# A change to a kernel

A Trainium2 kernel in raw Bass. Each change is traced through the code before it is run; then its result is given, and at the end why.

## The inputs

From the reference program:

~~~python
kernel_name = 'mk_gnn_resnorm_d2_gnn_r32_dc1c50'
~~~

The reference program's inputs, by name, type and shape:

~~~text
x: float32 [3125, 64]
src: int32 [103125]
dst: int32 [103125]
edge_type_32: int32 [103125]
L0_gnn_W: float32 [64, 64]
L0_gnn_b: float32 [64]
L1_gnn_basis: float32 [30, 64, 64]
L1_gnn_coeff: float32 [32, 30]
L1_gnn_self_weight: float32 [64, 64]
L1_gnn_bias: float32 [64]
~~~

## The kernel

This version passes the check below. Parts that the changes do not touch are left out, as marked.

~~~python
from contextlib import ExitStack
import concourse.bass as bass
from concourse import mybir
N, D, E, R, B = 3125, 64, 103125, 32, 30
LO, HI = 125, 25
P = 128
J = 4
GE = J * P
NG = -(-E // GE)
C = -(-NG // P)
GP = C * P
NPAIR = NG // 2
NQUAD = NG // 4
ONE = LO
W = 18
KW = W * HI
ND = N + 19
Q2 = 2
KW2 = Q2 * LO
ROUND = 12582912.0
FAR = -1048576.0
EPS = 1e-5
TOPVAL = 1024.0
TINY = 1e-30
RW = (R + 1) * D
KEYS, LOS, KEY2, ROWS = range(4)
def build(nc, x, src, dst, typ, w, b, basis, coeff, selfw, bias, out):
    fp32, i32 = mybir.dt.float32, mybir.dt.int32
    fp16 = mybir.dt.float16
    ALU, ACT, AX = mybir.AluOpType, mybir.ActivationFunctionType, mybir.AxisListType
    ctx = ExitStack()
    with ctx:
        def sb(name, shape, dt):
            return ctx.enter_context(nc.sbuf_tensor(name, shape, dt))
        def sem(name):
            return ctx.enter_context(nc.semaphore(name))
        rel_dram = nc.dram_tensor("rel_dram", (R, D, D), fp32, kind="Internal").ap()
        count_dram = nc.dram_tensor("count_dram", (HI, N), fp16, kind="Internal").ap()
        deg_dram = nc.dram_tensor("deg_dram", (N,), fp32, kind="Internal").ap()
        table = nc.dram_tensor("table", (N * R, D), fp32, kind="Internal").ap()
        adj = sb("adj", [P, HI, ND], fp16)
        adj_flat = adj[:, :, :].rearrange("p h n -> p (h n)")
        def inside(first_hi, words, dt=fp32):
            start = first_hi * ND
            return adj_flat[:, start:start + 2 * words].bitcast(dt)
        TM = C * GE
        TAIL = 12
        def tm(n, dt=fp32):
            start = 18 * ND + n * 2 * TM
            return adj_flat[:, start:start + 2 * TM].bitcast(dt)
        raw = [tm(n, i32) for n in range(3)]
        srcF, dstF, typF, hiF, keyF, key2F = (tm(n) for n in range(3, 9))
        eid = adj_flat[:, 18 * ND + 9 * 2 * TM:18 * ND + 9 * 2 * TM + 2 * GE].bitcast(fp32)
        basis_sb = inside(12, D * D)
        rel_sb = inside(15, D * D)
        oh2 = inside(0, 2 * J * KW2).rearrange("p (s j k) -> p s j k", s=2, j=J)
        got = inside(13, 4 * J * D).rearrange("p (s j d) -> p s j d", s=4, j=J)
        acc = inside(4, (HI + Q2) * D)
        y = inside(7, HI * D).rearrange("p (h d) -> p h d", h=HI)
        iota_2 = inside(9, KW2)
        y2 = inside(10, HI * D).rearrange("p (h d) -> p h d", h=HI)
        u0 = sb("u0", [P, 2 * RW], fp16)
        split1 = u0[:, 0:HI * 2 * D].rearrange("p (h d) -> p h d", h=HI)
        xT = u0[0:D, 0:2 * J * P * 2].bitcast(fp32).rearrange("p (s n) -> p s n", s=2)
        rel16 = u0[:, :].rearrange("p (k n) -> p k n", k=2)
        u1 = sb("u1", [P, 4 * J * GP], fp16)
        split2 = u1[:, 0:HI * 2 * D].rearrange("p (h d) -> p h d", h=HI)
        keys = u1[:, 0:2 * J * GP].bitcast(fp32).rearrange("p (j g) -> p j g", j=J)
        los = u1[:, 2 * J * GP:4 * J * GP].bitcast(fp32).rearrange("p (j g) -> p j g", j=J)
        head = u1[:, 0:2 * (2 * D + B + R)].bitcast(fp32)
        wt, wsb = head[0:D, 0:D], head[0:D, D:2 * D]
        cfsb, cft = head[0:R, 2 * D:2 * D + B], head[0:B, 2 * D + B:]
        key2 = sb("key2", [P, J, GP], fp32)
        rows = sb("rows", [P, J, GP], fp32)
        prop = sb("prop", [P, HI, D], fp32)
        xs = sb("xs", [P, HI, D], fp32)
        u2 = sb("u2", [P, 2 * J * (KW + P)], fp16)
        relF = u2[:, 0:2 * RW].bitcast(fp32)
        ohk = u2[:, 0:2 * J * KW].rearrange("p (s j k) -> p s j k", s=2, j=J)
        ohl = u2[:, 2 * J * KW:].rearrange("p (s j k) -> p s j k", s=2, j=J)
        stage = u2[:, 0:4 * 2 * 512].bitcast(fp32).rearrange("p (s n) -> p s n", s=4)
        iota_k = sb("iota_k", [P, KW], fp16)
        ident = sb("ident", [P, P], fp32)
        bvec = sb("bvec", [P, D], fp32)
        biasvec = sb("biasvec", [P, D], fp32)
        sm = sb("sm", [P, 6], fp32)
        sm2 = sb("sm2", [P, 6], fp32)
        tabl = sb("tabl", [D, GP], i32)
# ... lines 89 to 91 left out
        dinv = sb("dinv", [P, HI], fp32)
        dinv2 = sb("dinv2", [P, HI], fp32)
        rind = sb("rind", [P, HI], fp32)
        deg = sb("deg", [P, HI], fp32)
        u3 = sb("u3", [P, 7 * D], fp32)
        tmp = u3[:, 0:3 * D].rearrange("p (n d) -> p n d", n=3)
        x1 = u3[:, 3 * D:5 * D].rearrange("p (s d) -> p s d", s=2)
        x16 = u3[:, 5 * D:7 * D].bitcast(fp16).rearrange("p (s k d) -> p s k d", s=2, k=2)
        away4 = u0[:, 0:4 * J * LO].rearrange("p (s j k) -> p s j k", s=4, j=J)
        x1T = u2[:, 4 * 2 * 512:4 * 2 * 512 + 2 * P].rearrange("p (s n) -> p s n", s=2)
        ident16 = sb("ident16", [P, P], fp16)
        onesrow = sb("onesrow", [1, P], fp32)
        top = sb("top", [P, 2], fp32)
        one_top = sb("one_top", [1, 4], fp32)
        scales = sb("scales", [P, 4], fp32)
        dinv_s = sb("dinv_s", [P, HI], fp32)
        stats = sb("stats", [P, 6], fp32)
        mv = sb("mv", [P, 2], fp32)
        rstd = sb("rstd", [P, 2], fp32)
        idx = sb("idx", [P, 4, J], i32)
        count_part = split1[:, :, 0:HI]
        degp = u2[:, 0:2 * HI].bitcast(fp32)
        degh = u2[0:HI, 2 * HI:2 * HI + 2 * LO].bitcast(fp32)
        mean = inside(6, 2 * HI)[:, 0:HI]
        var = inside(6, 2 * HI)[:, HI:]
        epsv = sb("epsv", [P, 1], fp32)
        ps = ctx.enter_context(nc.psum_tensor("ps", [P, 8, 512], fp32))
# ... lines 119 to 121 left out
        s_x, s_small, s_basis, s_self, s_rel, s_relw, s_bias = (sem(n) for n in ("s_x", "s_small", "s_basis", "s_self", "s_rel", "s_relw", "s_bias"))
        s_c0, s_ident, s_const, s_eid = (sem(n) for n in ("s_c0", "s_ident", "s_const", "s_eid"))
        s_head, s_wt, s_relps, s_relsb, s_xT, s_xTs, s_xw, s_xws = (sem(n) for n in ("s_head", "s_wt", "s_relps", "s_relsb", "s_xT", "s_xTs", "s_xw", "s_xws"))
        d_step = sem("d_step")
        s_keysF, s_keyT, s_keysb, s_rowT, s_rows, s_zero = (sem(n) for n in ("s_keysF", "s_keyT", "s_keysb", "s_rowT", "s_rows", "s_zero"))
        key_ready, win_done, win_free = (sem(n) for n in ("key_ready", "win_done", "win_free"))
        s_deg, s_prop, s_hop, s_hopfree, s_split2, s_var, s_std = (sem(n) for n in ("s_deg", "s_prop", "s_hop", "s_hopfree", "s_split2", "s_var", "s_std"))
        s_x1, s_x1ps, s_x1T, s_y, s_ysb, s_selfps, s_selfsb = (sem(n) for n in ("s_x1", "s_x1ps", "s_x1T", "s_y", "s_ysb", "s_selfps", "s_selfsb"))
        s_yout = [sem(f"s_yout{i}") for i in range(4)]
        s_adjfree, s_accz, slot_taken = sem("s_adjfree"), sem("s_accz"), sem("slot_taken")
        oh2_ready, msg_done, msg_free, idx_ready = (sem(n) for n in ("oh2_ready", "msg_done", "msg_free", "idx_ready"))
        s_got = [sem(f"s_got{i}") for i in range(4)]
        s_cnt, s_degp, lo_ready, s_away, s_lo1 = (sem(n) for n in ("s_cnt", "s_degp", "lo_ready", "s_away", "s_lo1"))
        s_id16, s_rel16, s_top, s_topT, s_onetop, s_scale = (sem(n) for n in ("s_id16", "s_rel16", "s_top", "s_topT", "s_onetop", "s_scale"))
        s_fv, s_fs, s_fin, s_out = sem("s_fv"), sem("s_fs"), sem("s_fin"), sem("s_out")
        block = ctx.enter_context(nc.Block())
        FULL = E // GE
        TOP = FULL - P
        LAST = E - FULL * GE
        @block.sync
        def _(sp):
            sp.wait_ge(s_pad, 3)
            for a, r, s in ((dst, raw[1], s_dst), (src, raw[0], s_src), (typ, raw[2], s_typ)):
                v = r.rearrange("p (c e) -> p c e", c=C)
                sp.dma_start(v[:, 0, :], a[0:P * GE].rearrange("(p e) -> p e", p=P)).then_inc(s, 16)
                sp.dma_start(v[0:TOP, 1, :], a[P * GE:FULL * GE].rearrange("(p e) -> p e", e=GE)).then_inc(s, 16)
                sp.dma_start(v[TOP:TOP + 1, 1, 0:LAST], a[FULL * GE:E].rearrange("(p e) -> p e", p=1)).then_inc(s, 16)
            sp.wait_ge(s_relsb, 8)
            sp.dma_start(rel_dram.rearrange("r i o -> r (i o)"), rel_sb[0:R, :]).then_inc(s_relw, 16)
            sp.wait_ge(s_relw, 16)
            sp.wait_ge(s_prop, 1)
            sp.dma_start(count_dram[None, :, :], adj[ONE:ONE + 1, :, 0:N]).then_inc(s_cnt, 16)
            sp.wait_ge(s_cnt, 16)
            sp.dma_start(count_part[0:LO], count_dram.rearrange("h (p m) -> p h m", p=LO)).then_inc(s_cnt, 16)
            sp.wait_ge(s_degp, 1)
            sp.dma_start(deg_dram.rearrange("(p m) -> p m", p=LO), degp[0:LO, :]).then_inc(s_cnt, 16)
            sp.wait_ge(s_cnt, 48)
            sp.dma_start(degh, deg_dram.rearrange("(h l) -> h l", l=LO)).then_inc(s_cnt, 16)
            sp.wait_ge(s_deg, 1)
            for half in (relF[0:D], relF[D:2 * D]):
                sp.dma_start(half[:, 0:R * D].rearrange("i (r o) -> i r o", r=R), rel_dram.rearrange("r i o -> i r o")).then_inc(s_rel, 16)
                sp.dma_start(half[:, R * D:(R + 1) * D], selfw).then_inc(s_rel, 16)
            tv = table.rearrange("(n r) d -> n (r d)", r=R)
            for q in range(HI):
                for c in range(4):
                    sp.wait_ge(s_ysb, 4 * q + c + 1)
                    sp.dma_start(tv[q * LO:(q + 1) * LO, c * 512:(c + 1) * 512], stage[0:LO, c, :]).then_inc(s_yout[c], 16)
            sp.wait_ge(s_fin, 1)
            sp.dma_start(out.rearrange("(h l) d -> l h d", l=LO), y[0:LO, :, :]).then_inc(s_out, 16)
            sp.wait_ge(s_out, 16)
        @block.gpsimd
        def _(pool):
            pool.memset(raw[0], 0).then_inc(s_pad, 1)
            pool.memset(raw[1], N - 1).then_inc(s_pad, 1)
            pool.memset(raw[2], 0).then_inc(s_pad, 1)
            pool.memset(ident[:], 0.0).then_inc(s_c0, 1)
            pool.wait_ge(s_c0, 1)
            pool.affine_select(out=ident[:], in_=ident[:], compare_op=ALU.not_equal, fill=1.0, base=0,
                               pattern=[[-1, P]], channel_multiplier=1).then_inc(s_ident, 1)
            pool.iota(eid, [[1, GE]], base=P * GE - E, channel_multiplier=GE,
                      allow_small_or_imprecise_dtypes=True).then_inc(s_eid, 1)
            pool.iota(iota_k[:], [[1, KW]], base=0, channel_multiplier=0, allow_small_or_imprecise_dtypes=True).then_inc(s_const, 1)
            pool.memset(onesrow[:], 1.0).then_inc(s_c0, 1)
            pool.memset(ohl, 0.0).then_inc(s_c0, 1)
            pool.wait_ge(s_c0, 3)
            pool.memset(ohl[:, :, :, ONE:ONE + 1], 1.0).then_inc(s_lo1, 1)
            pool.nop().then_inc(s_const, 1)
            pool.memset(epsv[:], EPS).then_inc(s_const, 1)
            pool.memset(inside(0, TAIL * ND // 2), 0.0).then_inc(s_zero, 1)
            pool.wait_ge(s_keyT, 8)
            pool.wait_ge(s_relw, 16)
            pool.memset(inside(TAIL, 5 * ND // 2), 0.0).then_inc(s_zero, 1)
            pool.wait_ge(s_rows, 1)
            m2 = pool.value_load(passes[0:1, 1:2], min_val=1, max_val=N)
            for c in range(4):
                pool.wait_ge(s_yout[c], 16 * HI)
            pool.iota(iota_2, [[1, KW2]], base=0, channel_multiplier=0, allow_small_or_imprecise_dtypes=True).then_inc(s_const, 1)
            with pool.Fori(0, m2) as v:
                def gather(g, s):
                    pool.wait_ge(idx_ready, v * NG + g + 1)
                    pool.sem_inc(slot_taken, 1)
                    for j in range(J):
                        pool.indirect_dma_start(got[:, s, j, :], None, table,
                                                bass.IndirectOffsetOnAxis(ap=idx[:, s, j:j + 1], axis=0)).then_inc(s_got[s], 16)
                with pool.Fori(0, NQUAD) as i:
                    for s in range(4):
                        gather(i * 4 + s, s)
                for s in range(2):
                    gather(NQUAD * 4 + s, s)
        @block.scalar
        def _(act):
            act.dma_start(wsb, w).then_inc(s_small, 16)
            act.dma_start(cfsb, coeff).then_inc(s_small, 16)
            act.dma_start(xs[0:LO, :, :], x.rearrange("(h l) d -> l h d", l=LO)).then_inc(s_x, 16)
            act.dma_start(basis_sb[0:B, :], basis.rearrange("b i o -> b (i o)")).then_inc(s_basis, 16)
            act.dma_start(bvec[:], b[None, :].to_broadcast([P, D])).then_inc(s_bias, 16)
            act.dma_start(biasvec[:], bias[None, :].to_broadcast([P, D])).then_inc(s_bias, 16)
            act.wait_ge(s_head, 2)
            act.copy(wt, ps[0:D, 0, 0:D]).then_inc(s_wt, 1)
            act.copy(cft, ps[0:B, 1, 0:R]).then_inc(s_wt, 1)
            for k in range(8):
                act.wait_ge(s_relps, k + 1)
                act.copy(rel_sb[0:R, k * 512:(k + 1) * 512], ps[0:R, 2 + k % 2, :]).then_inc(s_relsb, 1)
            for k in range(7):
                n = min(4, HI - 4 * k)
                act.wait_ge(s_xT, k + 1)
                if k >= 2:
                    act.wait_ge(s_xw, k - 1)
                act.copy(xT[:, k % 2, 0:n * LO], ps[0:D, 4 + k % 2, 0:n * LO]).then_inc(s_xTs, 1)
                act.wait_ge(s_xw, k + 1)
                act.copy(prop[0:LO, 4 * k:4 * k + n, :], ps[0:LO, 6 + k % 2, 0:n * D].rearrange("p (n d) -> p n d", n=n)).then_inc(s_xws, 1)
            act.wait_ge(s_rows, 1)
# ... lines 234 to 238 left out
            with act.Fori(0, m1) as v:
                def distance(g, s):
                    act.wait_ge(lo_ready, v * NG + g + 1)
                    for j in range(J):
                        last = act.activation(away4[:, s, j, :], iota_k[:, 0:LO], ACT.Abs, bias=los[:, j, bass.ds(g, 1)])
                    last.then_inc(s_away, 1)
                def one_hot(g, s):
                    act.wait_ge(s_away, v * NG + g + 1)
                    act.wait_ge(win_done, v * NG + g + 1)
                    act.activation(ohl[:, s % 2, :, 0:LO], away4[:, s, :, :], ACT.Relu, scale=-1.0, bias=1.0).then_inc(lo_ready, 1)
                distance(0, 0)
                with act.Fori(0, NQUAD) as i:
                    for s in range(4):
# ... lines 252 to 256 left out
            act.wait_ge(s_var, 1)
            act.wait_ge(s_const, 3)
            act.activation(dinv[:], deg[:], ACT.Sqrt).then_inc(s_std, 1)
            for q in range(HI):
                act.wait_ge(s_var, q + 2)
                act.activation(rstd[0:LO, q % 2:q % 2 + 1], mv[0:LO, 1:2], ACT.Sqrt, bias=epsv[0:LO, :]).then_inc(s_std, 1)
                act.wait_ge(s_x1ps, q + 1)
                act.copy(x1T[:, q % 2, 0:LO], ps16[:, 0:LO]).then_inc(s_x1T, 1)
                for c in range(4):
                    act.wait_ge(s_y, 4 * q + c + 1)
                    if q >= 1:
                        act.wait_ge(s_yout[c], 16 * q)
# ... lines 269 to 272 left out
                def number(g, s):
                    act.wait_ge(msg_done, v * NG + g + 1)
                    act.copy(idx[:, s, :], rows[:, :, bass.ds(g, 1)].rearrange("p j o -> p (j o)")).then_inc(idx_ready, 1)
                with act.Fori(0, NQUAD) as i:
                    for s in range(4):
                        number(i * 4 + s, s)
                for s in range(2):
                    number(NQUAD * 4 + s, s)
            act.wait_ge(s_fv, 1)
            act.activation(var[0:LO, :], var[0:LO, :], ACT.Sqrt, bias=epsv[0:LO, :], scale=1.0 / D).then_inc(s_fs, 1)
        @block.tensor
        def _(pe):
            pe.wait_ge(s_ident, 1)
# ... lines 286 to 291 left out
                if k >= 2:
                    pe.wait_ge(s_relsb, k - 1)
                pe.matmul(ps[0:R, 2 + k % 2, :], cft, basis_sb[0:B, k * 512:(k + 1) * 512], start=True, stop=True).then_inc(s_relps, 1)
            pe.wait_ge(s_x, 16)
            def x_transpose(k):
                n = min(4, HI - 4 * k)
                if k >= 2:
                    pe.wait_ge(s_xTs, k - 1)
                for m in range(n):
                    last = pe.transpose(ps[0:D, 4 + k % 2, m * LO:(m + 1) * LO], xs[0:LO, 4 * k + m, :], ident[0:LO, 0:LO])
                last.then_inc(s_xT, 1)
            x_transpose(0)
            for k in range(7):
                if k < 6:
                    x_transpose(k + 1)
# ... lines 307 to 310 left out
                for m in range(n):
                    last = pe.matmul(ps[0:LO, 6 + k % 2, m * D:(m + 1) * D], xT[:, k % 2, m * LO:(m + 1) * LO], wt, start=True, stop=True)
                last.then_inc(s_xw, 1)
            pe.wait_ge(s_xws, 7)
            def greatest(k):
                pe.wait_ge(s_top, k + 1)
                pe.transpose(ps[0:1, 2, 0:P], top[:, k:k + 1], ident[:]).then_inc(s_topT, 1)
                pe.wait_ge(s_onetop, k + 1)
                pe.matmul(ps[:, 2, 0:2], onesrow[:], one_top[0:1, 2 * k:2 * k + 2], start=True, stop=True).then_inc(s_topT, 1)
            pe.wait_ge(s_keysF, 1)
            for k in range(6):
                last = pe.transpose(ps[0:1, k // 4, (k % 4) * P:(k % 4 + 1) * P], sm[:, k:k + 1], ident[:])
            last.then_inc(s_rowT, 1)
            for k, (arr, need) in enumerate(((srcF, 2), (typF, 2), (keyF, 3), (key2F, 3))):
                pe.wait_ge(s_keysF, need)
                v = arr.rearrange("p (c j e) -> p c j e", c=C, j=J)
                for c in range(C):
                    t = 2 + (2 * k + c) % 6
                    if 2 * k + c >= 6:
                        pe.wait_ge(s_keysb, 1)
                    for j in range(J):
                        last = pe.transpose(ps[:, t, j * P:(j + 1) * P], v[:, c, j, :], ident[:])
                    last.then_inc(s_keyT, 1)
            pe.wait_ge(s_rows, 1)
            m1 = pe.value_load(passes[0:1, 0:1], min_val=1, max_val=N)
            pe.wait_ge(s_keysb, 4)
            pe.sem_inc(win_done, 2)
            with pe.Fori(0, m1) as v:
                with pe.Fori(0, NPAIR) as i:
                    for s in range(2):
                        pe.wait_ge(lo_ready, v * NG + i * 2 + s + 5)
                        pe.wait_ge(key_ready, v * NG + i * 2 + s + 1)
                        pe.wait_ge(win_free, v * NG + i * 2 + s + 1)
                        for j in range(J):
                            last = pe.matmul(ps[:, s, 0:KW], ohl[:, s, j, :], ohk[:, s, j, :], start=(j == 0), stop=(j == J - 1))
                        last.then_inc(win_done, 1)
            greatest(0)
            pe.wait_ge(s_scale, 1)
            pe.wait_ge(s_cnt, 64)
            pe.transpose(ps[0:LO, 2, 0:HI], degh, ident[0:HI, 0:HI]).then_inc(s_deg, 1)
            def hop(q, parts, n):
                if n >= 2:
                    pe.wait_ge(s_hopfree, n - 1)
                for h in range(HI):
                    last = pe.matmul(ps[0:LO, n % 2, 0:2 * D], adj[:, h, q * LO:(q + 1) * LO], parts[:, h, :], start=(h == 0), stop=(h == HI - 1))
                last.then_inc(s_hop, 1)
# ... lines 357 to 360 left out
                    greatest(1)
            pe.wait_ge(s_split2, HI)
            hop(0, split2, HI)
            for q in range(HI):
                if q < HI - 1:
                    hop(q + 1, split2, HI + q + 1)
                if q == 0:
                    pe.wait_ge(s_rel16, 1)
                if q == 0:
                    pe.wait_ge(s_id16, 1)
                pe.wait_ge(s_x1, q + 1)
                pe.transpose(ps16[:, 0:LO], x16[0:LO, q % 2, :, :].rearrange("p t d -> p (t d)"), ident16[0:LO, 0:LO]).then_inc(s_x1ps, 1)
                pe.wait_ge(s_x1T, q + 1)
                for c in range(4):
                    if q >= 1:
                        pe.wait_ge(s_ysb, 4 * (q - 1) + c + 1)
# ... lines 377 to 405 left out
        def _(dve):
            steps = [0]
            def step(ins):
                steps[0] += 1
                ins.then_inc(d_step, 1)
                dve.wait_ge(d_step, steps[0])
            def chunked(a, c):
                return a.rearrange("p (c e) -> p c e", c=C)[:, c, :]
# ... lines 414 to 453 left out
            for k, to in enumerate((los, rows, keys, key2)):
                for c in range(C):
                    dve.wait_ge(s_keyT, 2 * k + c + 1)
                    last = dve.tensor_copy(to[:, :, c * P:(c + 1) * P],
                                           ps[:, 2 + (2 * k + c) % 6, :].rearrange("p (j n) -> p j n", j=J))
                step(last)
                dve.nop().then_inc(s_keysb, 1)
            dve.wait_ge(s_relw, 16)
            dve.memset(inside(TAIL + 5, 4 * ND), 0.0).then_inc(s_zero, 1)
            m1 = dve.value_load(passes[0:1, 0:1], min_val=1, max_val=N)
            dve.wait_ge(s_const, 3)
            dve.wait_ge(s_zero, 3)
            dve.sem_inc(win_free, 2)
            with dve.Fori(0, m1) as v:
                def one_hots(g, s):
                    for j in range(J):
                        last = dve.tensor_scalar(ohk[:, s, j, :], iota_k[:], keys[:, j, bass.ds(g, 1)], None, ALU.is_equal)
                    last.then_inc(key_ready, 1)
                def add_window(g, s, done):
                    base = dve.value_load(bases[0:1, bass.ds(g, 1)], min_val=0, max_val=N)
                    dve.wait_ge(win_done, done + 2)
                    dve.wait_ge(win_free, done + 1)
                    a = adj[:, :, bass.ds(base, W)]
                    dve.tensor_tensor(a, a, ps[:, s, 0:KW].rearrange("p (n h) -> p h n", h=HI), ALU.add).then_inc(win_free, 1)
# ... lines 478 to 492 left out
            def magnitude(k, of, want):
                step(dve.tensor_reduce(top[:, k:k + 1] if want == P else top[0:want, k:k + 1], of, axis=AX.XY if len(of.shape) == 3 else AX.X, op=ALU.max, apply_absolute_value=True))
                dve.nop().then_inc(s_top, 1)
            def scale(k):
                dve.wait_ge(s_topT, 2 * k + 1)
                a, c = one_top[0:1, 2 * k:2 * k + 1], one_top[0:1, 2 * k + 1:2 * k + 2]
                step(dve.tensor_reduce(a, ps[0:1, 2, 0:P], axis=AX.X, op=ALU.max))
                step(dve.tensor_scalar(c, a, TINY, 1.0 / TOPVAL, ALU.max, ALU.mult))
                step(dve.reciprocal(a, c))
                dve.nop().then_inc(s_onetop, 1)
                dve.wait_ge(s_topT, 2 * k + 2)
                step(dve.tensor_copy(scales[:, 2 * k:2 * k + 2], ps[:, 2, 0:2]))
                dve.nop().then_inc(s_scale, 1)
# ... lines 506 to 513 left out
            dve.memset(split1, 0.0)
            step(dve.memset(split2, 0.0))
            dve.wait_ge(s_deg, 1)
            dve.tensor_scalar(rind[0:LO, :], ps[0:LO, 2, 0:HI], 1.0, None, ALU.max)
            step(dve.tensor_scalar(deg[0:LO, :], ps[0:LO, 2, 0:HI], 1.0, None, ALU.add))
            dve.nop().then_inc(s_var, 1)
            step(dve.reciprocal(rind[0:LO, :], rind[0:LO, :]))
            dve.wait_ge(s_std, 1)
            step(dve.reciprocal(dinv[:], dinv[:]))
            dve.tensor_tensor(dinv2[:], dinv[:], dinv[:], ALU.mult)
            dve.tensor_scalar(dinv_s[:], dinv[:], scales[:, 1:2], None, ALU.mult)
            def over_blocks(a):
                return a[0:LO, :, None].to_broadcast([LO, HI, D])
            def two_parts(to, of):
                step(dve.tensor_copy(to(0), of))
                step(dve.tensor_tensor(to(1), of, to(0), ALU.subtract))
# ... lines 530 to 533 left out
            def hop_sum(n):
                dve.wait_ge(s_hop, n + 1)
                step(dve.tensor_reduce(tmp[0:LO, 0, :], ps[0:LO, n % 2, 0:2 * D].rearrange("p (k d) -> p d k", k=2), axis=AX.X, op=ALU.add))
                dve.nop().then_inc(s_hopfree, 1)
# ... lines 538 to 553 left out
            def self_part(q):
                step(dve.tensor_tensor(xs[0:LO, q, :], x1[0:LO, q % 2, :], biasvec[0:LO, :], ALU.add))
                dve.wait_ge(s_selfps, q + 1)
                dve.scalar_tensor_tensor(xs[0:LO, q, :], ps[0:LO, 7, 0:D], scales[0:LO, 3:4], xs[0:LO, q, :], ALU.mult, ALU.add).then_inc(s_selfsb, 1)
            for q in range(HI):
                hop_sum(HI + q)
                step(dve.scalar_tensor_tensor(tmp[0:LO, 0, :], tmp[0:LO, 0, :], dinv_s[0:LO, q:q + 1], prop[0:LO, q, :], ALU.mult, ALU.add))
                step(dve.scalar_tensor_tensor(tmp[0:LO, 1, :], tmp[0:LO, 0, :], 0.0, xs[0:LO, q, :], ALU.max, ALU.add))
                step(dve.bn_stats(stats[0:LO, :], tmp[0:LO, 1, :]))
                dve.bn_aggr(mv[0:LO, :], stats[0:LO, :]).then_inc(s_var, 1)
                dve.wait_ge(s_std, q + 2)
                step(dve.reciprocal(rstd[0:LO, q % 2:q % 2 + 1], rstd[0:LO, q % 2:q % 2 + 1]))
                step(dve.tensor_scalar(x1[0:LO, q % 2, :], tmp[0:LO, 1, :], mv[0:LO, 0:1], rstd[0:LO, q % 2:q % 2 + 1], ALU.subtract, ALU.mult))
                if q >= 2:
                    dve.wait_ge(s_x1ps, q - 1)
                two_parts(lambda k: x16[0:LO, q % 2, k, :], x1[0:LO, q % 2, :])
                dve.nop().then_inc(s_x1, 1)
                if q >= 1:
                    self_part(q - 1)
            self_part(HI - 1)
            m2 = dve.value_load(passes[0:1, 1:2], min_val=1, max_val=N)
            dve.memset(acc, 0.0).then_inc(s_accz, 1)
            dve.wait_ge(s_const, 4)
            dve.wait_ge(s_accz, 1)
            dve.sem_inc(msg_free, 2)
            with dve.Fori(0, m2) as v:
                def one_hots2(g, s, n):
                    dve.wait_ge(msg_done, n + 2)
                    dve.tensor_tensor(oh2[:, s, :, :], iota_2[:, None, :].to_broadcast([P, J, KW2]),
                                      key2[:, :, bass.ds(g, 1)].to_broadcast([P, J, KW2]), ALU.is_equal).then_inc(oh2_ready, 1)
                def add_message(g, s, done):
                    col = dve.value_load(columns[0:1, bass.ds(g, 1)], min_val=0, max_val=HI * D)
                    dve.wait_ge(msg_done, done + 4)
                    dve.wait_ge(msg_free, done + 1)
                    a = acc[0:LO, bass.ds(col, Q2 * D)].rearrange("p (q d) -> p q d", q=Q2)
                    dve.tensor_tensor(a, a, ps[0:LO, 2 * s:2 * s + 2, 0:D], ALU.add).then_inc(msg_free, 1)
# ... lines 590 to 598 left out
                add_message(NG - 1, 1, v * NG + NG)
                dve.tensor_scalar(key2[:], key2[:], -float(KW2), None, ALU.add).then_inc(s_accz, 1)
                dve.tensor_scalar(columns, columns, float(Q2 * D), float(HI * D), ALU.add, ALU.min).then_inc(s_accz, 1)
                dve.wait_ge(s_accz, v * 2 + 3)
            a3 = acc[0:LO, 0:HI * D].rearrange("p (h d) -> p h d", h=HI)
            yv, y2v = y[0:LO], y2[0:LO]
            step(dve.tensor_tensor(yv, a3, rind[0:LO, :, None].to_broadcast([LO, HI, D]), ALU.mult))
            step(dve.tensor_tensor(yv, yv, xs[0:LO], ALU.add))
            step(dve.tensor_reduce(mean[0:LO, :], yv, axis=AX.X, op=ALU.add))
            step(dve.tensor_scalar(mean[0:LO, :], mean[0:LO, :], 1.0 / D, None, ALU.mult))
            step(dve.tensor_tensor(yv, yv, mean[0:LO, :, None].to_broadcast([LO, HI, D]), ALU.subtract))
            step(dve.tensor_tensor(y2v, yv, yv, ALU.mult))
            step(dve.tensor_reduce(var[0:LO, :], y2v, axis=AX.X, op=ALU.add))
            dve.nop().then_inc(s_fv, 1)
            dve.wait_ge(s_fs, 1)
            step(dve.reciprocal(var[0:LO, :], var[0:LO, :]))
            step(dve.tensor_tensor(yv, yv, var[0:LO, :, None].to_broadcast([LO, HI, D]), ALU.mult))
            dve.nop().then_inc(s_fin, 1)
_INS = ['x', 'src', 'dst', 'edge_type_32', 'L0_gnn_W', 'L0_gnn_b', 'L1_gnn_basis', 'L1_gnn_coeff', 'L1_gnn_self_weight', 'L1_gnn_bias']
def kernel(**inputs):
    import numpy as _np
    import concourse.bacc as _bacc
    from concourse import mybir as _mybir
    from concourse.bass_utils import run_bass_kernel_spmd as _run
    nc = _bacc.Bacc("TRN2", target_bir_lowering=False, num_devices=1)
    arrays, args = {}, []
    for name in _INS:
        a = _np.ascontiguousarray(inputs[name])
        arrays[f"in_{name}"] = a
        args.append(nc.dram_tensor(f"in_{name}", a.shape, _mybir.dt.from_np(a.dtype), kind="ExternalInput").ap())
    out = nc.dram_tensor("out", (N, D), _mybir.dt.float32, kind="ExternalOutput").ap()
    build(nc, *args, out)
    r = _run(nc, [arrays], core_ids=[0])
    return r.results[0]["out"]
~~~

## The check

Each version is built for the chip and then run in the instruction-level simulator with its race detector on. The run must end, and the outputs must be finite and agree with the reference within bounds. A version can fail by a data race, a semaphore race, a deadlock, NaN or inf, wrong values, a read of memory that it has not written, or a refusal by the build. The simulator fills memory that was never written with NaN and refuses most reads of bytes that still belong to an earlier tile. The race detector takes semaphore waits and drains, with what follows from them, as order. Queue order serves between TensorE's matmuls and transposes, except in the row-tile case below; on another engine it does not order a compute instruction's write after an earlier compute instruction's read, whatever the distance. It also counts as data races, when nothing orders them, two engines on one PSUM bank and 32-partition quadrant, reads included; two matmuls from different row tiles of one tiling mode into one bank and quadrant; and two Pool instructions in which different Q7 cores both read or both write the same 16 partitions, the cores being counted from each operand's start partition. A wait on an engine's compute instruction covers its earlier compute instructions. Most reads of SBUF or PSUM bytes last written under another tensor's name are refused, padding included.

## Change 1, to the kernel above

~~~diff
--- before.py
+++ after.py
@@ -22,6 +22,7 @@
 EPS = 1e-5
 TOPVAL = 1024.0
 TINY = 1e-30
+HALVES = ((0, HI // 2 + 1), (HI // 2 + 1, HI))
 RW = (R + 1) * D
 KEYS, LOS, KEY2, ROWS = range(4)
 def build(nc, x, src, dst, typ, w, b, basis, coeff, selfw, bias, out):
@@ -49,8 +50,14 @@
             start = 18 * ND + n * 2 * TM
             return adj_flat[:, start:start + 2 * TM].bitcast(dt)
         raw = [tm(n, i32) for n in range(3)]
-        srcF, dstF, typF, hiF, keyF, key2F = (tm(n) for n in range(3, 9))
+        srcF, typF, keyF, key2F, hiF, dstF = (tm(n) for n in range(3, 9))
         eid = adj_flat[:, 18 * ND + 9 * 2 * TM:18 * ND + 9 * 2 * TM + 2 * GE].bitcast(fp32)
+        LISTS = 18 * ND + 3 * 2 * TM
+        zero_first = adj_flat[:, 0:TAIL * ND].bitcast(fp32)
+        zero_weights = adj_flat[:, TAIL * ND:18 * ND].bitcast(fp32)
+        zero_raw = adj_flat[:, 18 * ND:LISTS].bitcast(fp32)
+        zero_rest = adj_flat[:, LISTS + 4 * 2 * TM:HI * ND].bitcast(fp32)
+        zero_lists = [adj_flat[:, LISTS + k * 4 * TM:LISTS + (k + 1) * 4 * TM].bitcast(fp32) for k in range(2)]
         basis_sb = inside(12, D * D)
         rel_sb = inside(15, D * D)
         oh2 = inside(0, 2 * J * KW2).rearrange("p (s j k) -> p s j k", s=2, j=J)
@@ -67,22 +74,21 @@
         split2 = u1[:, 0:HI * 2 * D].rearrange("p (h d) -> p h d", h=HI)
         keys = u1[:, 0:2 * J * GP].bitcast(fp32).rearrange("p (j g) -> p j g", j=J)
         los = u1[:, 2 * J * GP:4 * J * GP].bitcast(fp32).rearrange("p (j g) -> p j g", j=J)
-        head = u1[:, 0:2 * (2 * D + B + R)].bitcast(fp32)
+        head = sb("head", [P, 2 * D + B + R], fp32)
+        bvec, biasvec = head[:, 0:D], head[:, D:2 * D]
         wt, wsb = head[0:D, 0:D], head[0:D, D:2 * D]
         cfsb, cft = head[0:R, 2 * D:2 * D + B], head[0:B, 2 * D + B:]
         key2 = sb("key2", [P, J, GP], fp32)
         rows = sb("rows", [P, J, GP], fp32)
         prop = sb("prop", [P, HI, D], fp32)
         xs = sb("xs", [P, HI, D], fp32)
-        u2 = sb("u2", [P, 2 * J * (KW + P)], fp16)
+        u2 = sb("u2", [P, 2 * J * KW + 4 * J * P], fp16)
         relF = u2[:, 0:2 * RW].bitcast(fp32)
         ohk = u2[:, 0:2 * J * KW].rearrange("p (s j k) -> p s j k", s=2, j=J)
-        ohl = u2[:, 2 * J * KW:].rearrange("p (s j k) -> p s j k", s=2, j=J)
+        ohl = u2[:, 2 * J * KW:].rearrange("p (s j k) -> p s j k", s=4, j=J)
         stage = u2[:, 0:4 * 2 * 512].bitcast(fp32).rearrange("p (s n) -> p s n", s=4)
         iota_k = sb("iota_k", [P, KW], fp16)
         ident = sb("ident", [P, P], fp32)
-        bvec = sb("bvec", [P, D], fp32)
-        biasvec = sb("biasvec", [P, D], fp32)
         sm = sb("sm", [P, 6], fp32)
         sm2 = sb("sm2", [P, 6], fp32)
         tabl = sb("tabl", [D, GP], i32)
@@ -92,6 +98,7 @@
         dinv = sb("dinv", [P, HI], fp32)
         dinv2 = sb("dinv2", [P, HI], fp32)
         rind = sb("rind", [P, HI], fp32)
+        divisor = sb("divisor", [P, HI], fp32)
         deg = sb("deg", [P, HI], fp32)
         u3 = sb("u3", [P, 7 * D], fp32)
         tmp = u3[:, 0:3 * D].rearrange("p (n d) -> p n d", n=3)
@@ -100,13 +107,13 @@
         away4 = u0[:, 0:4 * J * LO].rearrange("p (s j k) -> p s j k", s=4, j=J)
         x1T = u2[:, 4 * 2 * 512:4 * 2 * 512 + 2 * P].rearrange("p (s n) -> p s n", s=2)
         ident16 = sb("ident16", [P, P], fp16)
-        onesrow = sb("onesrow", [1, P], fp32)
+        onesrow = u3[0:1, 3 * D:3 * D + P]
         top = sb("top", [P, 2], fp32)
         one_top = sb("one_top", [1, 4], fp32)
         scales = sb("scales", [P, 4], fp32)
         dinv_s = sb("dinv_s", [P, HI], fp32)
         stats = sb("stats", [P, 6], fp32)
-        mv = sb("mv", [P, 2], fp32)
+        mv = sb("mv", [P, 4], fp32)
         rstd = sb("rstd", [P, 2], fp32)
         idx = sb("idx", [P, 4, J], i32)
         count_part = split1[:, :, 0:HI]
@@ -133,7 +140,7 @@
         s_got = [sem(f"s_got{i}") for i in range(4)]
         s_cnt, s_degp, lo_ready, s_away, s_lo1 = (sem(n) for n in ("s_cnt", "s_degp", "lo_ready", "s_away", "s_lo1"))
         s_id16, s_rel16, s_top, s_topT, s_onetop, s_scale = (sem(n) for n in ("s_id16", "s_rel16", "s_top", "s_topT", "s_onetop", "s_scale"))
-        s_fv, s_fs, s_fin, s_out = sem("s_fv"), sem("s_fs"), sem("s_fin"), sem("s_out")
+        s_fd, s_fv, s_fs, s_fin, s_out = sem("s_fd"), sem("s_fv"), sem("s_fs"), sem("s_fin"), sem("s_out")
         block = ctx.enter_context(nc.Block())
         FULL = E // GE
         TOP = FULL - P
@@ -149,6 +156,9 @@
             sp.wait_ge(s_relsb, 8)
             sp.dma_start(rel_dram.rearrange("r i o -> r (i o)"), rel_sb[0:R, :]).then_inc(s_relw, 16)
             sp.wait_ge(s_relw, 16)
+            sp.wait_ge(s_xw, 7)
+            sp.dma_start(bvec, b[None, :].to_broadcast([P, D])).then_inc(s_bias, 16)
+            sp.dma_start(biasvec, bias[None, :].to_broadcast([P, D])).then_inc(s_bias, 16)
             sp.wait_ge(s_prop, 1)
             sp.dma_start(count_dram[None, :, :], adj[ONE:ONE + 1, :, 0:N]).then_inc(s_cnt, 16)
             sp.wait_ge(s_cnt, 16)
@@ -166,9 +176,10 @@
                 for c in range(4):
                     sp.wait_ge(s_ysb, 4 * q + c + 1)
                     sp.dma_start(tv[q * LO:(q + 1) * LO, c * 512:(c + 1) * 512], stage[0:LO, c, :]).then_inc(s_yout[c], 16)
-            sp.wait_ge(s_fin, 1)
-            sp.dma_start(out.rearrange("(h l) d -> l h d", l=LO), y[0:LO, :, :]).then_inc(s_out, 16)
-            sp.wait_ge(s_out, 16)
+            for k, h in enumerate(HALVES):
+                sp.wait_ge(s_fin, k + 1)
+                sp.dma_start(out.rearrange("(h l) d -> l h d", l=LO)[:, h[0]:h[1], :], y[0:LO, h[0]:h[1], :]).then_inc(s_out, 16)
+            sp.wait_ge(s_out, 32)
         @block.gpsimd
         def _(pool):
             pool.memset(raw[0], 0).then_inc(s_pad, 1)
@@ -181,16 +192,20 @@
             pool.iota(eid, [[1, GE]], base=P * GE - E, channel_multiplier=GE,
                       allow_small_or_imprecise_dtypes=True).then_inc(s_eid, 1)
             pool.iota(iota_k[:], [[1, KW]], base=0, channel_multiplier=0, allow_small_or_imprecise_dtypes=True).then_inc(s_const, 1)
-            pool.memset(onesrow[:], 1.0).then_inc(s_c0, 1)
+            pool.memset(onesrow, 1.0).then_inc(s_c0, 1)
             pool.memset(ohl, 0.0).then_inc(s_c0, 1)
             pool.wait_ge(s_c0, 3)
             pool.memset(ohl[:, :, :, ONE:ONE + 1], 1.0).then_inc(s_lo1, 1)
             pool.nop().then_inc(s_const, 1)
             pool.memset(epsv[:], EPS).then_inc(s_const, 1)
-            pool.memset(inside(0, TAIL * ND // 2), 0.0).then_inc(s_zero, 1)
-            pool.wait_ge(s_keyT, 8)
+            pool.memset(zero_first, 0.0).then_inc(s_zero, 1)
             pool.wait_ge(s_relw, 16)
-            pool.memset(inside(TAIL, 5 * ND // 2), 0.0).then_inc(s_zero, 1)
+            pool.memset(zero_weights, 0.0).then_inc(s_zero, 1)
+            pool.wait_ge(s_keysF, 3)
+            pool.memset(zero_raw, 0.0).then_inc(s_zero, 1)
+            pool.memset(zero_rest, 0.0).then_inc(s_zero, 1)
+            pool.wait_ge(s_keyT, 4)
+            pool.memset(zero_lists[0], 0.0).then_inc(s_zero, 1)
             pool.wait_ge(s_rows, 1)
             m2 = pool.value_load(passes[0:1, 1:2], min_val=1, max_val=N)
             for c in range(4):
@@ -214,20 +229,24 @@
             act.dma_start(cfsb, coeff).then_inc(s_small, 16)
             act.dma_start(xs[0:LO, :, :], x.rearrange("(h l) d -> l h d", l=LO)).then_inc(s_x, 16)
             act.dma_start(basis_sb[0:B, :], basis.rearrange("b i o -> b (i o)")).then_inc(s_basis, 16)
-            act.dma_start(bvec[:], b[None, :].to_broadcast([P, D])).then_inc(s_bias, 16)
-            act.dma_start(biasvec[:], bias[None, :].to_broadcast([P, D])).then_inc(s_bias, 16)
             act.wait_ge(s_head, 2)
             act.copy(wt, ps[0:D, 0, 0:D]).then_inc(s_wt, 1)
             act.copy(cft, ps[0:B, 1, 0:R]).then_inc(s_wt, 1)
             for k in range(8):
                 act.wait_ge(s_relps, k + 1)
                 act.copy(rel_sb[0:R, k * 512:(k + 1) * 512], ps[0:R, 2 + k % 2, :]).then_inc(s_relsb, 1)
-            for k in range(7):
+            def x_copy(k):
                 n = min(4, HI - 4 * k)
                 act.wait_ge(s_xT, k + 1)
                 if k >= 2:
                     act.wait_ge(s_xw, k - 1)
-                act.copy(xT[:, k % 2, 0:n * LO], ps[0:D, 4 + k % 2, 0:n * LO]).then_inc(s_xTs, 1)
+                act.copy(xT[:, k % 2, 0:n * LO], ps[0:D, k % 2, 0:n * LO]).then_inc(s_xTs, 1)
+            for k in range(7):
+                n = min(4, HI - 4 * k)
+                if k == 0:
+                    x_copy(0)
+                if k < 6:
+                    x_copy(k + 1)
                 act.wait_ge(s_xw, k + 1)
                 act.copy(prop[0:LO, 4 * k:4 * k + n, :], ps[0:LO, 6 + k % 2, 0:n * D].rearrange("p (n d) -> p n d", n=n)).then_inc(s_xws, 1)
             act.wait_ge(s_rows, 1)
@@ -245,7 +264,7 @@
                 def one_hot(g, s):
                     act.wait_ge(s_away, v * NG + g + 1)
                     act.wait_ge(win_done, v * NG + g + 1)
-                    act.activation(ohl[:, s % 2, :, 0:LO], away4[:, s, :, :], ACT.Relu, scale=-1.0, bias=1.0).then_inc(lo_ready, 1)
+                    act.activation(ohl[:, s, :, 0:LO], away4[:, s, :, :], ACT.Relu, scale=-1.0, bias=1.0).then_inc(lo_ready, 1)
                 distance(0, 0)
                 with act.Fori(0, NQUAD) as i:
                     for s in range(4):
@@ -257,11 +276,15 @@
             act.wait_ge(s_var, 1)
             act.wait_ge(s_const, 3)
             act.activation(dinv[:], deg[:], ACT.Sqrt).then_inc(s_std, 1)
+            def deviation(q):
+                act.wait_ge(s_var, q + 2)
+                act.activation(rstd[0:LO, q % 2:q % 2 + 1], mv[0:LO, 2 * (q % 2) + 1:2 * (q % 2) + 2], ACT.Sqrt, bias=epsv[0:LO, :]).then_inc(s_std, 1)
+            deviation(0)
             for q in range(HI):
-                act.wait_ge(s_var, q + 2)
-                act.activation(rstd[0:LO, q % 2:q % 2 + 1], mv[0:LO, 1:2], ACT.Sqrt, bias=epsv[0:LO, :]).then_inc(s_std, 1)
                 act.wait_ge(s_x1ps, q + 1)
                 act.copy(x1T[:, q % 2, 0:LO], ps16[:, 0:LO]).then_inc(s_x1T, 1)
+                if q < HI - 1:
+                    deviation(q + 1)
                 for c in range(4):
                     act.wait_ge(s_y, 4 * q + c + 1)
                     if q >= 1:
@@ -278,8 +301,18 @@
                         number(i * 4 + s, s)
                 for s in range(2):
                     number(NQUAD * 4 + s, s)
-            act.wait_ge(s_fv, 1)
-            act.activation(var[0:LO, :], var[0:LO, :], ACT.Sqrt, bias=epsv[0:LO, :], scale=1.0 / D).then_inc(s_fs, 1)
+            def squares(k):
+                h = HALVES[k]
+                act.wait_ge(s_fv, k + 1)
+                act.activation(y2[0:LO, h[0]:h[1], :], y[0:LO, h[0]:h[1], :], ACT.Square).then_inc(s_fs, 1)
+            def deviations(k):
+                g = var[0:LO, HALVES[k][0]:HALVES[k][1]]
+                act.wait_ge(s_fv, 3 + k)
+                act.activation(g, g, ACT.Sqrt, bias=epsv[0:LO, :], scale=1.0 / D).then_inc(s_fd, 1)
+            squares(0)
+            squares(1)
+            deviations(0)
+            deviations(1)
         @block.tensor
         def _(pe):
             pe.wait_ge(s_ident, 1)
@@ -292,14 +325,35 @@
                 if k >= 2:
                     pe.wait_ge(s_relsb, k - 1)
                 pe.matmul(ps[0:R, 2 + k % 2, :], cft, basis_sb[0:B, k * 512:(k + 1) * 512], start=True, stop=True).then_inc(s_relps, 1)
+            pe.wait_ge(s_relsb, 8)
+            def greatest(k):
+                pe.wait_ge(s_top, k + 1)
+                pe.transpose(ps[0:1, 2, 0:P], top[:, k:k + 1], ident[:]).then_inc(s_topT, 1)
+                pe.wait_ge(s_onetop, k + 1)
+                pe.matmul(ps[:, 2, 0:2], onesrow, one_top[0:1, 2 * k:2 * k + 2], start=True, stop=True).then_inc(s_topT, 1)
+            pe.wait_ge(s_keysF, 1)
+            for k in range(6):
+                last = pe.transpose(ps[0:1, k // 4, (k % 4) * P:(k % 4 + 1) * P], sm[:, k:k + 1], ident[:])
+            last.then_inc(s_rowT, 1)
+            for k, (arr, need) in enumerate(((srcF, 2), (typF, 2), (keyF, 3), (key2F, 3))):
+                pe.wait_ge(s_keysF, need)
+                v = arr.rearrange("p (c j e) -> p c j e", c=C, j=J)
+                for c in range(C):
+                    t = 2 + (2 * k + c) % 4
+                    if 2 * k + c >= 4 and c == 0:
+                        pe.wait_ge(s_keysb, k - 1)
+                    for j in range(J):
+                        last = pe.transpose(ps[:, t, j * P:(j + 1) * P], v[:, c, j, :], ident[:])
+                    last.then_inc(s_keyT, 1)
             pe.wait_ge(s_x, 16)
             def x_transpose(k):
                 n = min(4, HI - 4 * k)
                 if k >= 2:
                     pe.wait_ge(s_xTs, k - 1)
                 for m in range(n):
-                    last = pe.transpose(ps[0:D, 4 + k % 2, m * LO:(m + 1) * LO], xs[0:LO, 4 * k + m, :], ident[0:LO, 0:LO])
+                    last = pe.transpose(ps[0:D, k % 2, m * LO:(m + 1) * LO], xs[0:LO, 4 * k + m, :], ident[0:LO, 0:LO])
                 last.then_inc(s_xT, 1)
+            pe.wait_ge(s_rows, 1)
             x_transpose(0)
             for k in range(7):
                 if k < 6:
@@ -311,39 +365,24 @@
                 for m in range(n):
                     last = pe.matmul(ps[0:LO, 6 + k % 2, m * D:(m + 1) * D], xT[:, k % 2, m * LO:(m + 1) * LO], wt, start=True, stop=True)
                 last.then_inc(s_xw, 1)
-            pe.wait_ge(s_xws, 7)
-            def greatest(k):
-                pe.wait_ge(s_top, k + 1)
-                pe.transpose(ps[0:1, 2, 0:P], top[:, k:k + 1], ident[:]).then_inc(s_topT, 1)
-                pe.wait_ge(s_onetop, k + 1)
-                pe.matmul(ps[:, 2, 0:2], onesrow[:], one_top[0:1, 2 * k:2 * k + 2], start=True, stop=True).then_inc(s_topT, 1)
-            pe.wait_ge(s_keysF, 1)
-            for k in range(6):
-                last = pe.transpose(ps[0:1, k // 4, (k % 4) * P:(k % 4 + 1) * P], sm[:, k:k + 1], ident[:])
-            last.then_inc(s_rowT, 1)
-            for k, (arr, need) in enumerate(((srcF, 2), (typF, 2), (keyF, 3), (key2F, 3))):
-                pe.wait_ge(s_keysF, need)
-                v = arr.rearrange("p (c j e) -> p c j e", c=C, j=J)
-                for c in range(C):
-                    t = 2 + (2 * k + c) % 6
-                    if 2 * k + c >= 6:
-                        pe.wait_ge(s_keysb, 1)
-                    for j in range(J):
-                        last = pe.transpose(ps[:, t, j * P:(j + 1) * P], v[:, c, j, :], ident[:])
-                    last.then_inc(s_keyT, 1)
             pe.wait_ge(s_rows, 1)
             m1 = pe.value_load(passes[0:1, 0:1], min_val=1, max_val=N)
             pe.wait_ge(s_keysb, 4)
-            pe.sem_inc(win_done, 2)
+            pe.sem_inc(win_done, 4)
             with pe.Fori(0, m1) as v:
-                with pe.Fori(0, NPAIR) as i:
-                    for s in range(2):
-                        pe.wait_ge(lo_ready, v * NG + i * 2 + s + 5)
-                        pe.wait_ge(key_ready, v * NG + i * 2 + s + 1)
-                        pe.wait_ge(win_free, v * NG + i * 2 + s + 1)
-                        for j in range(J):
-                            last = pe.matmul(ps[:, s, 0:KW], ohl[:, s, j, :], ohk[:, s, j, :], start=(j == 0), stop=(j == J - 1))
-                        last.then_inc(win_done, 1)
+                def window(g, s):
+                    o = s % 2
+                    pe.wait_ge(lo_ready, v * NG + g + 5)
+                    pe.wait_ge(key_ready, v * NG + g + 1)
+                    pe.wait_ge(win_free, v * NG + g + 1)
+                    for j in range(J):
+                        last = pe.matmul(ps[:, o, 0:KW], ohl[:, s, j, :], ohk[:, o, j, :], start=(j == 0), stop=(j == J - 1))
+                    last.then_inc(win_done, 1)
+                with pe.Fori(0, NQUAD) as i:
+                    for s in range(4):
+                        window(i * 4 + s, s)
+                for s in range(2):
+                    window(NQUAD * 4 + s, s)
             greatest(0)
             pe.wait_ge(s_scale, 1)
             pe.wait_ge(s_cnt, 64)
@@ -361,15 +400,16 @@
                     greatest(1)
             pe.wait_ge(s_split2, HI)
             hop(0, split2, HI)
+            hop(1, split2, HI + 1)
             for q in range(HI):
-                if q < HI - 1:
-                    hop(q + 1, split2, HI + q + 1)
                 if q == 0:
                     pe.wait_ge(s_rel16, 1)
                 if q == 0:
                     pe.wait_ge(s_id16, 1)
                 pe.wait_ge(s_x1, q + 1)
                 pe.transpose(ps16[:, 0:LO], x16[0:LO, q % 2, :, :].rearrange("p t d -> p (t d)"), ident16[0:LO, 0:LO]).then_inc(s_x1ps, 1)
+                if q < HI - 2:
+                    hop(q + 2, split2, HI + q + 2)
                 pe.wait_ge(s_x1T, q + 1)
                 for c in range(4):
                     if q >= 1:
@@ -455,14 +495,13 @@
                 for c in range(C):
                     dve.wait_ge(s_keyT, 2 * k + c + 1)
                     last = dve.tensor_copy(to[:, :, c * P:(c + 1) * P],
-                                           ps[:, 2 + (2 * k + c) % 6, :].rearrange("p (j n) -> p j n", j=J))
+                                           ps[:, 2 + (2 * k + c) % 4, :].rearrange("p (j n) -> p j n", j=J))
                 step(last)
                 dve.nop().then_inc(s_keysb, 1)
-            dve.wait_ge(s_relw, 16)
-            dve.memset(inside(TAIL + 5, 4 * ND), 0.0).then_inc(s_zero, 1)
+            dve.memset(zero_lists[1], 0.0).then_inc(s_zero, 1)
             m1 = dve.value_load(passes[0:1, 0:1], min_val=1, max_val=N)
             dve.wait_ge(s_const, 3)
-            dve.wait_ge(s_zero, 3)
+            dve.wait_ge(s_zero, 6)
             dve.sem_inc(win_free, 2)
             with dve.Fori(0, m1) as v:
                 def one_hots(g, s):
@@ -471,7 +510,7 @@
                     last.then_inc(key_ready, 1)
                 def add_window(g, s, done):
                     base = dve.value_load(bases[0:1, bass.ds(g, 1)], min_val=0, max_val=N)
-                    dve.wait_ge(win_done, done + 2)
+                    dve.wait_ge(win_done, done + 4)
                     dve.wait_ge(win_free, done + 1)
                     a = adj[:, :, bass.ds(base, W)]
                     dve.tensor_tensor(a, a, ps[:, s, 0:KW].rearrange("p (n h) -> p h n", h=HI), ALU.add).then_inc(win_free, 1)
@@ -514,10 +553,10 @@
             dve.memset(split1, 0.0)
             step(dve.memset(split2, 0.0))
             dve.wait_ge(s_deg, 1)
-            dve.tensor_scalar(rind[0:LO, :], ps[0:LO, 2, 0:HI], 1.0, None, ALU.max)
+            step(dve.tensor_scalar(divisor[0:LO, :], ps[0:LO, 2, 0:HI], 1.0, None, ALU.max))
             step(dve.tensor_scalar(deg[0:LO, :], ps[0:LO, 2, 0:HI], 1.0, None, ALU.add))
             dve.nop().then_inc(s_var, 1)
-            step(dve.reciprocal(rind[0:LO, :], rind[0:LO, :]))
+            step(dve.reciprocal(rind[0:LO, :], divisor[0:LO, :]))
             dve.wait_ge(s_std, 1)
             step(dve.reciprocal(dinv[:], dinv[:]))
             dve.tensor_tensor(dinv2[:], dinv[:], dinv[:], ALU.mult)
@@ -560,10 +599,10 @@
                 step(dve.scalar_tensor_tensor(tmp[0:LO, 0, :], tmp[0:LO, 0, :], dinv_s[0:LO, q:q + 1], prop[0:LO, q, :], ALU.mult, ALU.add))
                 step(dve.scalar_tensor_tensor(tmp[0:LO, 1, :], tmp[0:LO, 0, :], 0.0, xs[0:LO, q, :], ALU.max, ALU.add))
                 step(dve.bn_stats(stats[0:LO, :], tmp[0:LO, 1, :]))
-                dve.bn_aggr(mv[0:LO, :], stats[0:LO, :]).then_inc(s_var, 1)
+                dve.bn_aggr(mv[0:LO, 2 * (q % 2):2 * (q % 2) + 2], stats[0:LO, :]).then_inc(s_var, 1)
                 dve.wait_ge(s_std, q + 2)
                 step(dve.reciprocal(rstd[0:LO, q % 2:q % 2 + 1], rstd[0:LO, q % 2:q % 2 + 1]))
-                step(dve.tensor_scalar(x1[0:LO, q % 2, :], tmp[0:LO, 1, :], mv[0:LO, 0:1], rstd[0:LO, q % 2:q % 2 + 1], ALU.subtract, ALU.mult))
+                step(dve.tensor_scalar(x1[0:LO, q % 2, :], tmp[0:LO, 1, :], mv[0:LO, 2 * (q % 2):2 * (q % 2) + 1], rstd[0:LO, q % 2:q % 2 + 1], ALU.subtract, ALU.mult))
                 if q >= 2:
                     dve.wait_ge(s_x1ps, q - 1)
                 two_parts(lambda k: x16[0:LO, q % 2, k, :], x1[0:LO, q % 2, :])
@@ -571,10 +610,13 @@
                 if q >= 1:
                     self_part(q - 1)
             self_part(HI - 1)
+            dve.wait_ge(s_selfsb, HI)
             m2 = dve.value_load(passes[0:1, 1:2], min_val=1, max_val=N)
-            dve.memset(acc, 0.0).then_inc(s_accz, 1)
+            a3 = acc[0:LO, 0:HI * D].rearrange("p (h d) -> p h d", h=HI)
+            dve.memset(acc[:, HI * D:], 0.0).then_inc(s_accz, 1)
+            dve.tensor_tensor(a3, xs[0:LO], over_blocks(divisor), ALU.mult).then_inc(s_accz, 1)
+            dve.wait_ge(s_accz, 2)
             dve.wait_ge(s_const, 4)
-            dve.wait_ge(s_accz, 1)
             dve.sem_inc(msg_free, 2)
             with dve.Fori(0, m2) as v:
                 def one_hots2(g, s, n):
@@ -599,21 +641,28 @@
                 add_message(NG - 1, 1, v * NG + NG)
                 dve.tensor_scalar(key2[:], key2[:], -float(KW2), None, ALU.add).then_inc(s_accz, 1)
                 dve.tensor_scalar(columns, columns, float(Q2 * D), float(HI * D), ALU.add, ALU.min).then_inc(s_accz, 1)
-                dve.wait_ge(s_accz, v * 2 + 3)
-            a3 = acc[0:LO, 0:HI * D].rearrange("p (h d) -> p h d", h=HI)
-            yv, y2v = y[0:LO], y2[0:LO]
-            step(dve.tensor_tensor(yv, a3, rind[0:LO, :, None].to_broadcast([LO, HI, D]), ALU.mult))
-            step(dve.tensor_tensor(yv, yv, xs[0:LO], ALU.add))
-            step(dve.tensor_reduce(mean[0:LO, :], yv, axis=AX.X, op=ALU.add))
-            step(dve.tensor_scalar(mean[0:LO, :], mean[0:LO, :], 1.0 / D, None, ALU.mult))
-            step(dve.tensor_tensor(yv, yv, mean[0:LO, :, None].to_broadcast([LO, HI, D]), ALU.subtract))
-            step(dve.tensor_tensor(y2v, yv, yv, ALU.mult))
-            step(dve.tensor_reduce(var[0:LO, :], y2v, axis=AX.X, op=ALU.add))
-            dve.nop().then_inc(s_fv, 1)
-            dve.wait_ge(s_fs, 1)
-            step(dve.reciprocal(var[0:LO, :], var[0:LO, :]))
-            step(dve.tensor_tensor(yv, yv, var[0:LO, :, None].to_broadcast([LO, HI, D]), ALU.mult))
-            dve.nop().then_inc(s_fin, 1)
+                dve.wait_ge(s_accz, v * 2 + 4)
+            def over(a, h):
+                return a[0:LO, h[0]:h[1], None].to_broadcast([LO, h[1] - h[0], D])
+            for h in HALVES:
+                yh, m = y[0:LO, h[0]:h[1], :], mean[0:LO, h[0]:h[1]]
+                step(dve.tensor_reduce(m, a3[:, h[0]:h[1], :], axis=AX.X, op=ALU.add))
+                step(dve.tensor_scalar(m, m, 1.0 / D, None, ALU.mult))
+                step(dve.tensor_tensor(yh, a3[:, h[0]:h[1], :], over(mean, h), ALU.subtract))
+                dve.nop().then_inc(s_fv, 1)
+            for k, h in enumerate(HALVES):
+                g, rd = var[0:LO, h[0]:h[1]], rind[0:LO, h[0]:h[1]]
+                dve.wait_ge(s_fs, k + 1)
+                step(dve.tensor_reduce(g, y2[0:LO, h[0]:h[1], :], axis=AX.X, op=ALU.add))
+                step(dve.tensor_tensor(g, g, rd, ALU.mult))
+                step(dve.tensor_tensor(g, g, rd, ALU.mult))
+                dve.nop().then_inc(s_fv, 1)
+                dve.wait_ge(s_fd, k + 1)
+                step(dve.reciprocal(g, g))
+                step(dve.tensor_tensor(g, g, rd, ALU.mult))
+                yh = y[0:LO, h[0]:h[1], :]
+                step(dve.tensor_tensor(yh, yh, over(var, h), ALU.mult))
+                dve.nop().then_inc(s_fin, 1)
 _INS = ['x', 'src', 'dst', 'edge_type_32', 'L0_gnn_W', 'L0_gnn_b', 'L1_gnn_basis', 'L1_gnn_coeff', 'L1_gnn_self_weight', 'L1_gnn_bias']
 def kernel(**inputs):
     import numpy as _np
~~~

### Trace

1. Diff in order.
   - `HALVES` = (0,13),(13,25).
   - Lists in adj are reordered, and five `zero_*` views are added.
   - `head` becomes its own tensor, and `bvec`/`biasvec` lie over `wt`/`wsb`.
   - `u2` grows and `ohl` has 4 slots.
   - `divisor` is new, `onesrow` moves into `u3`, `mv` has 2 slots, `s_fd` is new.
   - SP loads the biases after `s_xw` 7 and stores the output in halves.
   - Pool zeroes in parts.
   - ACT runs `x_copy` one ahead, uses PSUM banks 0/1, advances `deviation`, and adds `squares`/`deviations`.
   - PE does key transposes first (banks 2..5), then x (banks 0/1), windows in quads, hops two ahead.
   - DVE seeds `acc` with xs*divisor and has a new tail.

2. Zero coverage. ND=3144, TM=1024, LISTS=56592+6144=62736. The views cover 0..37728, 37728..56592, 56592..62736, two lists views of 4096 elements up to 70928, and 70928..78600 = HI*ND. There is no gap. Increments of `s_zero`: Pool 5, DVE 1, and DVE waits 6.

3. Are those bytes free when zeroed?
   - Weights: basis_sb (37728..45920) and rel_sb (47160..55352) are released by `s_relw` 16, which follows `s_relsb` 8.
   - `zero_lists[0]` holds srcF and typF, whose transposes are keyT 1..4; Pool waits 4.
   - `zero_lists[1]` holds keyF and key2F; DVE has waited keyT 8.
   - Raw, hiF, dstF and eid go at `s_keysF` 3, when both keys exist. Whether DVE reads hiF or dstF later lies in left-out lines; the printed copies use only the four transposed arrays.

4. Space. Growth is u2 +2048, head +760, divisor +100, mv +8, less bvec, biasvec and onesrow 1024, giving +1892 bytes. Sum:
   - adj 157200, u0 8448, u1 8192, key2+rows 8192, prop+xs 12800, u2 11296: 206128.
   - iota_k 900, ident 512, head 760, sm+sm2 48, tabl 1024: 209372.
   - dinv, dinv2, rind, divisor, deg 500; u3 1792; ident16 256; the remaining small ones 256: 212176.
   
   The Trainium skill's SBUF page gives about 208 KiB, or about 212,800 bytes, usable. That leaves about 650 bytes. Lines 89 to 91 are left out and could hold small tensors; `passes`, `bases` and `columns` may be rows of `tabl`. Padding of small tensors to 32 bytes would take about 350. It appears to fit, narrowly.

5. Bias over weights. `wt` is last read by x matmul 6, which raises `s_xw` to 7, and SP waits 7. `wsb` was read by the head transposes before that. Could SP block a cycle? x matmuls need `s_rows` from DVE; the printed uses of biasvec are in `self_part`, far later. The `s_bias` wait is not printed. SP's raw loads and rel store precede this wait, so the front end is not held up.

6. PE order and banks. rel matmuls used banks 2/3; `s_relsb` 8 is waited before keys. The sm transposes use banks 0/1, after ACT's `wt`/`cft` copies, which precede its relsb copies. Keys: k=0 banks 2,3; k=1 banks 4,5; k=2 banks 2,3 after keysb 1; k=3 banks 4,5 after keysb 2. DVE uses the same `%4`. x_transpose into banks 0/1 waits `s_rows`, after DVE has made the rows from them. ACT then reads banks 0,1,6,7 while DVE reads 2..5, so they share no bank.

7. x loop. ACT: x_copy 0, x_copy 1, wait xw 1, prop 0, x_copy 2 (xT 3, xw 1), wait xw 2. PE: t0, t1, mm0, t2 (xTs 1), mm1, t3 (xTs 2). In the middle, t4 waits xTs 3 and x_copy 4 waits xw 3. At the end, x_copy 6 waits xw 5 and mm6 follows it. No circular wait appears. The removed `s_xws` 7 wait guarded banks 4..7 against keys; windows on banks 0/1 wait `lo_ready`, raised by ACT after all its copies.

8. Keys and los in u1 are now written before the x matmuls. With `head` separate, no weight is overwritten. xT shares u0 with away4, but ACT has waited xw 7 first.

9. Windows. `win_done` starts at 4. one_hot g waits g+1, so windows up to g-4 are done, exactly the slot's last user. g=0..3 pass at once; g=100 needs windows 0..96; g=201 needs 0..197, slot 1, last user 197. add_window waits done+4, meaning `done` windows finished, the same meaning as before with +2. PE: 50*4+2=202 windows, ohk and bank by s%2.

10. Does slot reuse hold over a second pass? At v=1, g=0 uses slot 0; the last user is window 200, since 202%4=2. The wait is 203, covering windows 0..198 only. That would be a race if m1>1. Does m1 exceed 1? W=18, and 512 edges at E/N=33 span about 16 to 17 nodes of a sorted list, so one pass is plausible. The away4 ring in the passing kernel wraps equally: `distance` at g=202 waits lo_ready 203, which leaves one_hot 200 uncovered. Unless left-out lines order it, that kernel would race too with two passes. So m1=1 is likely but not proved.

11. onesrow in u3[192:320] equals the x1 bytes. Pool writes it before `s_c0` 3. PE reads it in greatest(0) and greatest(1). x1 is first written in the second hop loop; scale(1) waits `s_topT` 4, and must precede uses of `scales[..3:4]` and, as it seems, rel16. The exact line is not printed. tmp ends at 192 and x16 starts at 320.

12. Second hop loop. hop(1) waits hopfree 25, which are the sums of the first loop. PE iteration q issues hop(q+2), waiting hopfree HI+q+1, reached before x1 q. ACT deviation(q+1) needs bn_aggr(q+1); DVE must first pass self_part(q-1), whose matmul belongs to PE iteration q-1 and needs ysb only of q-2. ACT has finished that, so no cycle. mv slot q%2 is rewritten at q+2, after `s_std` q+2 and a stepped DVE read. rstd's slot is read by a stepped instruction before the next bn_aggr of that slot. ps16 cannot lie in banks 0/1 without already clashing with DVE's hop_sum.

13. acc. The memset covers cols 1600..1728; the product covers 0:LO of cols 0..1600; all later reads use 0:LO. xs is guarded by `s_selfsb` 25, divisor by its step. accz counts 2, then each pass adds 2, so v*2+4 is right. Adj bytes are free, as DVE waited the last hop.

14. Tail. acc = div*(value), so centred acc squared, times rd twice, is the true variance sum; sqrt(./D+eps), reciprocal, times rd, is the factor for centred acc. This equals the former normalisation. s_fv goes 1,2,3,4; ACT waits 1,2,3,4; fs 1,2; fd 1,2. With DVE k=0 waiting fd 1, ACT needs fv 2 (already given) and fv 3 (given). y half 0 is rewritten after fs 1. acc ends at 16032, mean/var start at 18864, y at 22008, y2 at 31440: disjoint. SP waits 32 for both stores only.

15. Weighing. No certain fault was found. The riskiest new accesses are four-slot `ohl` over passes, closed inside one pass by `act.wait_ge(win_done, v * NG + g + 1)` with `pe.sem_inc(win_done, 4)`, and the narrow space total. A data race would come first if a second pass ran. The forecast is a pass.

Verdict before the run: it passes the check (chance of passing: 77 in 100).

### Result

The version passed the check.

## Why change 1 passed

A near version failed with a data race:

~~~text
RaceCondition: Single-core race (core 0)
READ(xs) without proper synchronization with prior op WRITE(xs) which is DVE instruction #1458, but this READ is only synchronized with DVE instructions through #1457.
Prior Instruction I-4651 : DVE TensorScalarPtr wait:S[s_selfps]>=25 out=[dt.float32@xs_set+1536:[[1600, 125], [1, 64]]] in=[dt.float32@ps_set+3584:[[4096, 125], [1, 64]], dt.float32@scales_set+3:[[4, 125], [1, 1]], dt.float32@xs_set+1536:[[1600, 125], [1, 64]]] op0=AluOpType.mult reverse0=False op1=AluOpType.add reverse1=False apply_transpose=False is_tensor_scalar_addr=False is_scalar_tensor_tensor=True is_tensor_tensor_scan=False negate_second_output=False  update:S[s_selfsb]++1
[cut]
~~~

From that version to this one:

~~~diff
--- before.py
+++ after.py
@@ -611,4 +611,5 @@
                     self_part(q - 1)
             self_part(HI - 1)
+            dve.wait_ge(s_selfsb, HI)
             m2 = dve.value_load(passes[0:1, 1:2], min_val=1, max_val=N)
             a3 = acc[0:LO, 0:HI * D].rearrange("p (h d) -> p h d", h=HI)
~~~

The riskiest point is the new seeding of `acc`. `dve.tensor_tensor(a3, xs[0:LO], over_blocks(divisor), ALU.mult)` now reads `xs` straight after the `self_part` calls. The last of them ends in `scalar_tensor_tensor(xs[0:LO, q, :], ...).then_inc(s_selfsb, 1)`, which is not a `step`. Earlier blocks are covered by later `step` waits, but the block of q=24 has none after it.

`dve.wait_ge(s_selfsb, HI)` closes this: 25 increments include that write. The near version differs only by lacking this line. Its message names DVE instruction #1458, a write at `xs_set+1536` (24*64) with `S[s_selfps]>=25` and `update:S[s_selfsb]++1`, while the reader is synchronized only through #1457. The reader is cut off; it is likely the seeding multiply.

After `self_part(HI - 1)`, the printed old code reads `xs` only in the tail. There `dve.wait_ge(s_accz, 1)`, on a later DVE memset, had already covered the write.

The deciding rule is the check's and the message's: Vector queue order does not order this read after the write. The Trainium skill's VectorE page also says its DRAIN does not make a same-engine read-after-write safe, but reports that one intervening DVE op removed the stale read. The `acc` memset stands between here, so harm on a chip is unclear (not run).

The trace in hindsight. The forecast was right. Step 13 decided it: "xs is guarded by `s_selfsb` 25" names the wait whose absence broke the near version. It gives the point half a sentence, and step 15 ranks the `ohl` ring and the space total as riskier. The result settles the space doubt of step 4: the build took the tensors, including those in the left-out lines. It also settles the left-out order of `scale(1)` in step 11 for this check. Step 10's guess that m1 is 1 rests partly on left-out lines; the pass agrees with it, but does not show what a second pass would do. Steps 3, 5 and 12 also lean on lines not printed, for hiF and dstF, `s_bias`, and the `ysb` increments and `ps16`.

To carry over. When a change moves a read of a Vector-written buffer earlier on the same engine, find the last write that has no wait after it and check that a wait on it, or on a later compute instruction of that engine, or an explicit drain, stands before the moved read.
